# A change to a kernel

A Trainium2 kernel in raw Bass. Each change is traced through the code before it is run; then its result is given, and at the end why.

## The inputs

From the reference program:

~~~python
kernel_name = 'mk_perceiver_d2_seqx_r4_71cb23'
~~~

The reference program's inputs, by name, type and shape:

~~~text
x: float32 [2, 256, 256]
ctx_512: float32 [2, 4096, 128]
L0_xattn_Wq: float32 [256, 256]
L0_xattn_Wkv: float32 [512, 128]
L0_xattn_Wo: float32 [256, 256]
L0_attn_conv_w: float32 [256, 1, 4]
L0_attn_conv_b: float32 [256]
L0_attn_A: float32 [256, 16]
L0_attn_Bp_w: float32 [16, 256]
L0_attn_Bp_b: float32 [16]
L0_attn_Cp_w: float32 [16, 256]
L0_attn_Cp_b: float32 [16]
L0_attn_D: float32 [256]
L0_attn_gate_w: float32 [256, 256]
L0_attn_gate_b: float32 [256]
L0_attn_out_w: float32 [256, 256]
L0_attn_out_b: float32 [256]
L0_attn_ln_g: float32 [256]
L0_attn_ln_b: float32 [256]
L0_ffn_w_freq_real: float32 [256, 256]
L0_ffn_w_freq_imag: float32 [256, 256]
L0_ffn_bias: float32 [256]
L1_xattn_Wq: float32 [256, 256]
L1_xattn_bq: float32 [256]
L1_xattn_Wk: float32 [128, 256]
L1_xattn_bk: float32 [256]
L1_xattn_Wv: float32 [128, 256]
L1_xattn_bv: float32 [256]
L1_attn_wq: float32 [256, 256]
L1_attn_bq: float32 [256]
L1_attn_wk: float32 [256, 256]
L1_attn_bk: float32 [256]
L1_attn_wv: float32 [256, 256]
L1_attn_bv: float32 [256]
L1_attn_wo: float32 [256, 256]
L1_attn_bo: float32 [256]
L1_ffn_W1: float32 [8, 1024, 256]
L1_ffn_W2: float32 [8, 256, 1024]
L1_ffn_Wr: float32 [8, 256]
~~~

## The kernel

This version passes the check below. Parts that the changes do not touch are left out, as marked.

~~~python
from contextlib import ExitStack
import numpy as np
import concourse.bass as bass
from concourse import mybir
F32 = mybir.dt.float32
F32R = mybir.dt.float32r
U32 = mybir.dt.uint32
ALU = mybir.AluOpType
ACT = mybir.ActivationFunctionType
AX = mybir.AxisListType
P = 128
B, L, D = 2, 256, 256
T = B * L
NT = T // P
QT = L // P
KF = D // P
S, LAT = 4096, 128
H, DH = 16, 16
SCALE = DH ** -0.5
EPS = 1e-5
NST, TAPS = 16, 4
E, F = 8, 1024
# ... lines 23 to 25 left out
GH = 4
NG = B * H // GH
KT = S // P
CK = 1024
NC = S // CK
PK = 512
NPC = B * S // PK
RB = 3 * DH
RS = 2 * RB
VW = GH * (DH + 1)
# ... lines 36 to 43 stand in the diff
    ctx = ExitStack()
    with ctx:
        def sb(name, shape, dt=F32):
            return ctx.enter_context(nc.sbuf_tensor(name, shape, dt))
        def sem(name):
            return ctx.enter_context(nc.semaphore(name))
        ps = ctx.enter_context(nc.psum_tensor("ps", [P, 8, 512], F32))
        k_stack = sb("k_stack", [P, 2, 2, S], F32R)
        qm_stack = sb("qm_stack", [P, 2, 2, 2 * L], F32R)
        qe_stack = sb("qe_stack", [P, 2, 2, 2 * L], F32R)
        k_hi = sb("k_hi", [P, 2, 2, PK], F32R)
        k_lo = sb("k_lo", [P, 2, 2, PK], F32R)
# ... lines 56 to 61 left out
        q_hi = k_stack[:, 1, 0, 0:2 * T].rearrange("p (c t) -> p c t", c=2)
        q_lo = k_stack[:, 1, 0, 2 * T:4 * T].rearrange("p (c t) -> p c t", c=2)
# ... lines 64 to 66 left out
        xnT = sb("xnT", [P, KF, T])
# ... lines 68 to 70 left out
        rstd = sb("rstd", [P, NT])
# ... lines 72 to 92 stand in the diff
        OB, LG, LB, FB, BV1, BV5, BO5, BQ5R = range(len(ROWS))
# ... lines 94 to 105 left out
        probs = carve(PRING, 512)
        o_raw = carve(NG + 1, L)
# ... lines 108 to 113 stand in the diff
        uf = carve(2, KF, D)
        assert off[0] <= 2 * KT * VW + PRING * 512 + (NG + 1) * L
        off[0] = 2 * KT * VW + PRING * 512 + (NG + 1) * L
# ... lines 117 to 163 left out
        oT5 = carve(KF, T)
# ... lines 165 to 186 left out
        iota5, iota6 = iota_t[:, :], iota_t[:, 0:E]
        umask3 = sb("umask3", [HU, H, TOPU])
        umask = sb("umask", [HU, 8])
# ... lines 190 to 197 stand in the diff
            if name not in sems:
                sems[name] = ctx.enter_context(nc.semaphore(name))
            return sems[name]
        block = ctx.enter_context(nc.Block())
        def f32(v):
            return v.bitcast(F32)
        def scaled_rows(v, n):
            return v.unsqueeze(1).to_broadcast([P, n, D])
        @block.sync
        def _(sp):
            for par in range(2):
                sp.sem_inc(s(f"st_out{par}"), CRED)
            sp.dma_start(X[:, :, :], a["x"].rearrange("(j p) f -> p j f", p=P)).then_inc(s("x_in"), 16)
            sp.dma_start(w_kv[:, :], a["wkvT"]).then_inc(s("w0_in"), 16)
# ... lines 212 to 273 stand in the diff
                    sp.wait_ge(s("mx_ready"), (g + 1) * UNITS)
                    load_q(qm_stack, "qm_in", g + 2, par)
                    for c in range(NC):
                        sp.wait_ge(s("s_ready"), 2 * KT * g + 2 * (KT // NC) * (c + 1))
                        load_k(g + 2, par, c)
                    load_q(qe_stack, "qe_in", g + 2, par)
                    sp.wait_ge(s("pv_done"), KT * (g + 1) + 2)
                    load_v(g + 2, par)
            for b in range(B):
                if b == 0:
                    sp.wait_ge(s("y2_ready"), 1)
                else:
                    sp.wait_ge(s("oc_ready"), 1)
                sp.dma_start(ctxT, a["ctxT"][:, b * S:(b + 1) * S]).then_inc(s("c4_in"), 16)
                sp.dma_start(ctxN, a["ctx"][b].rearrange("(k p) l -> p k l", p=P)).then_inc(s("c4_in"), 16)
# ... lines 289 to 293 left out
            sp.wait_ge(s("a5_done"), 1)
            for e in range(2):
                load_expert(e, e)
            with sp.Fori(0, E // 2 - 1) as i:
                for par in range(2):
                    sp.wait_ge(s("y_ready"), NT * (2 * i + par + 1) + NT)
                    load_expert(2 * i + par + 2, par)
            sp.wait_ge(s("x_done"), 1)
            sp.dma_start(a["out"].rearrange("(j p) f -> p j f", p=P), X[:, :, :]).then_inc(s("out_done"), 16)
            sp.wait_ge(s("out_done"), 16)
        @block.gpsimd
        def _(pool):
            steps = [0]
            def step(ins):
                steps[0] += 1
                ins.then_inc(s("pool_step"), 1)
                pool.wait_ge(s("pool_step"), steps[0])
# ... lines 311 to 315 left out
            onezero(ident[:, :], [(ALU.is_equal, 0, [[-1, P]], 1)])
# ... lines 317 to 331 stand in the diff
            step(pool.memset(head_ones, 1.0))
            hv = head_ones.rearrange("p (g c) -> p g c", g=4)
            step(pool.affine_select(out=hv, in_=hv, compare_op=ALU.is_equal, fill=0.0, base=-DH,
# ... lines 335 to 346 left out
            onezero(bd5[:, :, :].rearrange("p c (h u) -> p c h u", u=TOPU),
                    [(ALU.is_ge, 0, [[P, KF], [-DH, H], [0, TOPU]], 1),
# ... lines 349 to 357 stand in the diff
                for c in range(KF):
# ... lines 359 to 368 left out
            for k in range(16):
# ... lines 370 to 374 left out
                pool.tensor_tensor(qm5[:, k % 4, :, :], q.unsqueeze(1).to_broadcast([P, 4, P]),
                                   head_mask[:, 4 * (hq % 2):4 * (hq % 2) + 4].unsqueeze(2).to_broadcast([P, 4, P]),
# ... lines 377 to 445 stand in the diff
                        act.wait_ge(s("s_ready"), 2 * KT * g + 2 * st + bk + 1)
                        act.wait_ge(s("pv_done"), KT * g + st + 1)
# ... lines 448 to 458 stand in the diff
                    exp_pass(2 * i + par, par)
            for par in range(2):
# ... lines 461 to 473 stand in the diff
            for c in range(KF):
                act.wait_ge(s("gate_mm"), c + 1)
                act.activation(gate[:, c, :], ps[:, c, :], ACT.Silu, bias=vecs[:, GB, c:c + 1]
                               ).then_inc(s("gate_ready"), 1)
            for n in range(NST):
# ... lines 479 to 481 left out
                act.activation(c_bc[:, n % 2, :], ps[:, 2 + n % 2, :], ACT.Copy).then_inc(s("c_bc_ready"), 1)
# ... lines 483 to 529 left out
        def _(pe):
            def mm(out, lhsT, rhs, start=True, stop=True):
                return pe.matmul(out, lhsT, rhs, start=start, stop=stop, skip_group_check=True)
            pe.sem_inc(s("pv_done"), 2)
            pe.sem_inc(s("y_ready"), NT)
            def transpose_xn(k):
                pe.wait_ge(s("ln_xn"), TURNS[k])
                for c in range(KF):
                    for j in range(NT):
                        ins = pe.transpose(ps[:, 6 + c, j * P:(j + 1) * P], xn[:, j, c * P:(c + 1) * P], ident[:, :])
# ... lines 540 to 553 stand in the diff
                    n = 0
                    for wi, ti in terms[r]:
                        for c in range(KF):
                            ins = mm(ps[:, r, m * D:(m + 1) * D], wf[:, wi, c, m * P:(m + 1) * P], dft[:, ti, c, :],
# ... lines 558 to 563 stand in the diff
                for r in range(2):
                    for c in range(KF):
                        ins = mm(ps[:, 2, m * D:(m + 1) * D], dft[:, 3 + r, c, m * P:(m + 1) * P], uf[:, r, c, :],
# ... lines 567 to 595 stand in the diff
                q0 = (j % 2) * L + qt * P
                for hf in range(2):
                    k0 = c * CK + hf * 512
                    ins = mm(ps[:, 2 * (un % 2) + hf, :], qm_stack[0:RS, par, j // 2, q0:q0 + P],
                             k_stack[0:RS, par, j // 2, k0:k0 + 512])
                ins.then_inc(s("mx_ready"), 1)
            def grp(g, par):
                if isinstance(g, int):
                    return g // 2 + 1
                return loads[0]
            loads = [None]
            def max_turn(g):
                pe.wait_ge(s("nm_ready"), g + 1)
                for c in range(8):
                    ins = mm(ps[0:1, c // 4, (c % 4) * P:(c % 4 + 1) * P], nm_t[:, c:c + 1], ident_r[:, :])
# ... lines 611 to 617 stand in the diff
                    for ab in range(2):
                        ins = mm(ps[:, 4 + bk, ab * L:(ab + 1) * L],
                                 k_stack[0:RS + 1, par, bk, st * P:(st + 1) * P],
                                 qe_stack[0:RS + 1, par, bk, ab * L:(ab + 1) * L])
                    ins.then_inc(s("s_ready"), 1)
            def values(g, par, st):
                if st == 0:
                    pe.wait_ge(s(f"vs_in{par}"), 16 * grp(g, par))
# ... lines 626 to 632 left out
            def units_at(st):
                lo = min(UNITS, (st * UNITS + 27) // 28)
                hi = min(UNITS, ((st + 1) * UNITS + 27) // 28)
                return range(lo, hi)
            def group_pass(g, par, following, load_now, load_next):
                for st in range(KT):
# ... lines 639 to 644 left out
                    if following:
                        loads[0] = load_next
                        for un in units_at(st):
                            max_unit(g + 1, 1 - par, un)
                            if un == UNITS - 1:
# ... lines 650 to 661 stand in the diff
                group_pass(2 * i, 0, True, i + 1, i + 1)
                group_pass(2 * i + 1, 1, True, i + 1, i + 2)
            group_pass(NG - 2, 0, True, NG // 2, NG // 2)
            group_pass(NG - 1, 1, False, NG // 2, NG // 2)
            pe.wait_ge(s("o_evac"), NG + 2)
            pe.wait_ge(s("masks_ready"), 1)
            for g in range(NG):
                if g >= 2:
                    pe.wait_ge(s("o_norm"), g - 1)
                mm(ps[:, g % 2, 0:L], head_ones, o_raw[:, g + 1, :]).then_inc(s("o_sums"), 1)
            pe.wait_ge(s("wo_in"), 16 * GH)
            for j in range(NT):
                b = j // QT
                pe.wait_ge(s("o_norm"), 4 * (b + 1))
                for g in range(4):
                    ins = mm(ps[:, 2 + j // 2, (j % 2) * D:(j % 2 + 1) * D], o_n[:, 4 * b + g, (j % 2) * P:(j % 2 + 1) * P],
# ... lines 678 to 684 stand in the diff
                ins.then_inc(s("gate_mm"), 1)
# ... lines 686 to 691 left out
            def add_states(n):
                for c in range(KF):
                    k = KF * n + c
                    pe.wait_ge(s("hc_ready"), k + 1)
                    mm(ps[:, 4 + c, :], ident[:, :], hc[:, k % 4, :], n == 0, n == NST - 1).then_inc(s("hc_used"), 1)
            for n in range(NST):
                if n >= 2:
                    pe.wait_ge(s("b_used"), n - 1)
                mm(ps[:, n % 2, :], sel_n[:, n:n + 1].to_broadcast([64, P]), bc_hl[:, :]).then_inc(s("b_ready"), 1)
# ... lines 701 to 714 left out
            for j in range(NT):
                for c in range(KF):
                    ins = mm(ps[:, j // 2, (j % 2) * D:(j % 2 + 1) * D], xnT[:, c, j * P:(j + 1) * P], m_dft[:, c, :],
# ... lines 718 to 724 stand in the diff
                ins.then_inc(s("q1_mm"), 1)
# ... lines 726 to 735 left out
            for b in range(B):
# ... lines 737 to 780 left out
                for qt in range(QT):
# ... lines 782 to 798 stand in the diff
            for k in range(16):
# ... lines 800 to 848 left out
                ins.then_inc(s("oT5_mm"), 1)
# ... lines 850 to 860 stand in the diff
            ins.then_inc(s("r_mm"), 1)
            pe.wait_ge(s("r_copied"), 1)
            with pe.Fori(0, E // 2) as i:
# ... lines 864 to 881 left out
        def _(dve):
            steps = [0]
            def step(ins):
# ... lines 885 to 891 stand in the diff
                return ps[:, bank:bank + 2, :].rearrange("p a (b d) -> p (a b) d", d=D)
            def layernorm(k, src, transposed=True):
# ... lines 894 to 909 left out
# ... lines 910 to 917 stand in the diff
                dve.tensor_tensor(q_lo[:, c, :], ps[:, 4 + c, :], f32(q_hi[:, c, :]), ALU.subtract
                                  ).then_inc(s("q_lo_ready"), 1)
            dve.wait_ge(s("m_mm"), 1)
# ... lines 921 to 938 stand in the diff
                    dve.wait_ge(s("mx_ready"), UNITS * g + un + 1)
                    dve.tensor_reduce(mxp[:, 2 * j + qt, c:c + 1],
                                      ps[:, 2 * (un % 2):2 * (un % 2) + 2, :].rearrange("p a b -> p (a b)"),
                                      AX.X, ALU.max).then_inc(s("mx_used"), 1)
                dve.wait_ge(s("mx_used"), UNITS * (g + 1) + 2)
                dve.tensor_reduce(nm_t[:, :], mxp, AX.X, ALU.max, negate=True).then_inc(s("nm_ready"), 1)
# ... lines 945 to 951 stand in the diff
            max_pass(NG - 1, 1)
            for g in range(NG):
# ... lines 954 to 960 left out
            for c in range(KF):
                step(dve.memset(xpad[:, c, :, 0:TAPS - 1], 0.0))
            dve.wait_ge(s("ln_tr"), 2)
# ... lines 964 to 971 stand in the diff
                step(dve.tensor_scalar(cv, xpad[:, c, :, 0:L], conv_w[:, c, 0:1], vecs[:, CB, c:c + 1],
                                       ALU.mult, ALU.add))
                for t in range(1, TAPS):
# ... lines 975 to 1008 left out
            for c in range(KF):
                step(dve.scalar_tensor_tensor(yT[:, c, :], u[:, c, :], vecs[:, DD, c:c + 1], ps[:, 4 + c, :],
# ... lines 1011 to 1017 stand in the diff
            layernorm(2, xn, transposed=False)
            step(dve.tensor_tensor(xn[:, :, :], xn[:, :, :], scaled_rows(rows[:, LG, :], NT), ALU.mult))
# ... lines 1020 to 1036 left out
            for b in range(B):
# ... lines 1038 to 1047 left out
                dve.tensor_tensor(nm4f.unsqueeze(2), qb, mx4[:, :, 5:6], ALU.subtract).then_inc(s("nm4_cols"), 1)
# ... lines 1049 to 1123 left out
            dve.sem_inc(s("a5_done"), 1)
# ... lines 1125 to 1127 left out
            dve.tensor_copy(r6.rearrange("p a b -> p (a b)"), ps[:, 4, 0:NT * E]).then_inc(s("r_copied"), 1)
            dve.wait_ge(s("r_copied"), 1)
            step(dve.tensor_reduce(c6[:, :, 0:1], r6, AX.X, ALU.max))
            dve.tensor_tensor(r6, r6, c6[:, :, 0:1].to_broadcast([P, NT, E]), ALU.subtract).then_inc(s("r_ready"), 1)
# ... lines 1132 to 1159 left out
            dve.wait_ge(s("y_used"), NT * E + NT)
            dve.sem_inc(s("x_done"), 1)
_LAYOUT = {
    "x": ("x", lambda v: v.reshape(T, D)),
    "ctx": ("ctx_512", lambda v: v),
    "ctxT": ("ctx_512", lambda v: v.transpose(2, 0, 1).reshape(LAT, B * S)),
# ... lines 1166 to 1191 stand in the diff
    w = 2 * np.pi * ((k[:, None] * k[None, :]) % D) / D
    c, sn = np.cos(w), np.sin(w)
    return np.stack([c, sn, -sn, c / D, sn / D]).astype(np.float32)
def kernel(**inputs):
# ... lines 1196 to 1198 left out
    arrays, a = {}, {}
    for name, (source, layout) in _LAYOUT.items():
        arrays[f"in_{name}"] = np.ascontiguousarray(layout(np.asarray(inputs[source])))
# ... lines 1202 to 1207 stand in the diff
    a["out"] = nc.dram_tensor("out", (T, D), F32, kind="ExternalOutput").ap()
# ... lines 1209 to 1211 left out
~~~

## The check

Each version is built for the chip and then run in the instruction-level simulator with its race detector on. The run must end, and the outputs must be finite and agree with the reference within bounds. A version can fail by a data race, a semaphore race, a deadlock, NaN or inf, wrong values, a read of memory that it has not written, or a refusal by the build. The simulator fills memory that was never written with NaN and refuses most reads of bytes that still belong to an earlier tile.

## Change 1, to the kernel above

~~~diff
--- before.py
+++ after.py
@@ -36,8 +36,13 @@
 UNITS = 32
 PRING = 4
 TURNS = {0: 1, 1: 2, 3: 3, 4: 4, 5: 5, 6: 6}
-CRED = 16 * 12
+CRED = 16 * 3
+LOADQ, LOADK = 16 * 6, 16 * 3
 VECS = ("L0_attn_conv_b", "L0_attn_D", "L0_attn_gate_b", "L1_xattn_bq", "L1_xattn_bk", "L1_attn_bq", "L1_attn_bk")
+PACK = (("L0_attn_gate_w", D), ("L0_attn_out_w", D), ("L0_attn_Bp_w", NST), ("L0_attn_Cp_w", NST), ("L0_attn_Bp_w", NST),
+        ("L0_attn_Cp_w", NST), ("L1_xattn_Wq", D), ("L1_xattn_Wk", LAT), ("L1_attn_wq", D), ("L1_attn_wk", D),
+        ("L1_attn_wv", D), ("L1_attn_wo", D), ("L1_ffn_Wr", E), ("L0_attn_conv_w", TAPS), ("L0_attn_A", NST))
+AS_IS = ("L1_xattn_Wq", "L0_attn_conv_w", "L0_attn_A")
 ROWS = ("L0_attn_out_b", "L0_attn_ln_g", "L0_attn_ln_b", "L0_ffn_bias", "L1_xattn_bv", "L1_attn_bv", "L1_attn_bo",
         "L1_attn_bq")
 def perceiver(nc, a):
@@ -72,21 +77,22 @@
         w_a = sb("w_a", [P, KF, D])
         w_kv = sb("w_kv", [P, 2 * D])
         w_o = sb("w_o", [P, NG // B, D])
-        w_gate = sb("w_gate", [P, KF, D])
-        w_out = sb("w_out", [P, KF, D])
-        bc_w = sb("bc_w", [P, KF, 64])
+        w_all = sb("w_all", [P, KF, sum(n for _, n in PACK)])
+        col = [0]
+        def packed(*names):
+            n = sum(w for _, w in names)
+            v = w_all[:, :, col[0]:col[0] + n]
+            col[0] += n
+            return v
+        w_gate, w_out, bc_w, w_q1, w_k1 = (packed(*PACK[i:j]) for i, j in ((0, 1), (1, 2), (2, 6), (6, 7), (7, 8)))
+        w5 = [packed(PACK[i]) for i in range(8, 12)]
+        w_r, conv_w, a_log = (packed(PACK[i]) for i in range(12, 15))
         bc_b = sb("bc_b", [64, 1])
-        conv_w = sb("conv_w", [P, KF, TAPS])
         vecs = sb("vecs", [P, len(VECS), KF])
-        a_log = sb("a_log", [P, KF, NST])
         a_dec = sb("a_dec", [P, KF, NST])
         rows = sb("rows", [P, len(ROWS), D])
         m_dft = sb("m_dft", [P, KF, D])
-        w_q1 = sb("w_q1", [P, KF, D])
-        w_k1 = sb("w_k1", [P, KF, LAT])
         w_v1 = sb("w_v1", [P, D])
-        w5 = sb("w5", [P, 4, KF, D])
-        w_r = sb("w_r", [P, KF, E])
         head_mask = sb("head_mask", [P, 8])
         arena = sb("arena", [P, 13568])
         CB, DD, GB, BQ1, BK1, BQ5, BK5 = range(len(VECS))
@@ -108,6 +114,7 @@
         cx = carve(2, PK)
         v_stage = carve(2, NG // B, PK // P, VW)
         mxp = carve(8, NC)
+        k_full = probs.rearrange("p (r k) f -> p r k f", k=2)
         off[0] = 0
         dft = carve(5, KF, D)
         wf = carve(2, KF, D)
@@ -190,8 +197,8 @@
         sel_e = sb("sel_e", [2 * H, B, HU])
         bd5 = sb("bd5", [P, KF, HU])
         bdT5 = sb("bdT5", [HU, D])
-        qd = nc.dram_tensor("q_parts", [NG, 2, GH * DH, L], F32, kind="Internal").ap()
-        kd = nc.dram_tensor("k_parts", [NG, 2, GH * DH, S], F32, kind="Internal").ap()
+        qd = nc.dram_tensor("q_parts", [2, NG, GH * DH, L], F32, kind="Internal").ap()
+        kd = nc.dram_tensor("k_parts", [2, NG, GH * DH, S], F32, kind="Internal").ap()
         vd = nc.dram_tensor("v_parts", [NG, P, KT, VW], F32, kind="Internal").ap()
         sems = {}
         def s(name):
@@ -212,62 +219,73 @@
             sp.dma_start(w_a[:, :, :], a["wqT"].rearrange("(c p) n -> p c n", p=P)).then_inc(s("w0_in"), 16)
             for n in range(2):
                 sp.dma_start(cx[:, n, :], a["ctxT"][:, n * PK:(n + 1) * PK]).then_inc(s(f"cx_in{n}"), 16)
-            sp.wait_ge(s("q_hi_ready"), KF)
-            sp.wait_ge(s("q_lo_ready"), KF)
-            for g in range(NG):
-                b, c, r = g // 4, (g % 4) // 2, 64 * (g % 2)
-                for i, part in enumerate((q_hi, q_lo)):
-                    sp.dma_start(qd[g, i], f32(part[r:r + 64, c, b * L:(b + 1) * L])).then_inc(s("q_out"), 16)
             def load_ctx(n, par):
                 sp.dma_start(cx[:, par, :], a["ctxT"][:, bass.ds(n * PK, PK)]).then_inc(s(f"cx_in{par}"), 16)
             def store_parts(b, nb, n, par):
-                sp.wait_ge(s("kl_done"), 2 * n + 2 + 4)
-                sp.wait_ge(s("v_done"), 2 * n + 2 + 4)
-                for g in range(4):
-                    for i, part in enumerate((k_hi, k_lo)):
-                        sp.dma_start(kd[b * 4 + g, i, :, bass.ds(nb * PK, PK)],
-                                     f32(part[64 * (g % 2):64 * (g % 2) + 64, par, g // 2, :])
-                                     ).then_inc(s(f"st_out{par}"), 16)
-                for g in range(4):
-                    sp.dma_start(vd[b * 4 + g, :, bass.ds(nb * 4, 4), :],
-                                 v_stage[:, par, g, :, :]).then_inc(s(f"st_out{par}"), 16)
-            for b in range(B):
-                with sp.Fori(0, 4 if b == 0 else 3) as i:
-                    for par in range(2):
-                        n = (i + 4 * b) * 2 + par
-                        sp.wait_ge(s("kv_ready"), 4 * n + 4)
-                        load_ctx(n + 2, par)
-                        store_parts(b, i * 2 + par, n, par)
-            for par in range(2):
-                store_parts(1, 6 + par, NPC - 2 + par, par)
+                sp.wait_ge(s("kl_done"), 2 * n + 2)
+                sp.wait_ge(s("v_done"), 2 * n + 2 + 2)
+                for i, part in enumerate((k_hi, k_lo)):
+                    sp.dma_start(kd[i, 4 * b:4 * b + 4, :, bass.ds(nb * PK, PK)].rearrange(
+                        "(c g) r k -> (g r) c k", g=2), f32(part[:, par, :, :])).then_inc(s(f"st_out{par}"), 16)
+                sp.dma_start(vd[4 * b:4 * b + 4, :, bass.ds(nb * 4, 4), :].rearrange("g p k v -> p g k v"),
+                             v_stage[:, par, :, :, :]).then_inc(s(f"st_out{par}"), 16)
             def load_q(buf, name, g, par):
                 for ab in range(2):
                     for blk, hl in enumerate((0, 0, 1)):
-                        r = ab * RB + blk * DH
-                        src = qd[bass.ds(g, 1), hl].rearrange("g (r a d) q -> d (g r) a q", a=2, d=DH)[:, :, ab, :]
+                        r = blk * 2 * DH + ab * DH
+                        src = qd[hl, bass.ds(g, 1)].rearrange("g (r a d) q -> d (g r) a q", a=2, d=DH)[:, :, ab, :]
                         sp.dma_start(f32(buf[r:r + DH, par, :, ab * L:(ab + 1) * L]), src).then_inc(s(f"{name}{par}"), 16)
             def load_k(g, par, c):
-                for ab in range(2):
-                    for blk, hl in enumerate((0, 1, 0)):
-                        r = ab * RB + blk * DH
-                        src = kd[bass.ds(g, 1), hl, :, c * CK:(c + 1) * CK].rearrange(
-                            "g (r a d) k -> d (g r) a k", a=2, d=DH)[:, :, ab, :]
-                        sp.dma_start(f32(k_stack[r:r + DH, par, :, c * CK:(c + 1) * CK]), src
-                                     ).then_inc(s(f"ks_in{par}{c}"), 16)
+                for blk, hl in enumerate((0, 1, 0)):
+                    src = kd[hl, bass.ds(g, 1), :, c * CK:(c + 1) * CK].rearrange("g (r d) k -> d (g r) k", d=2 * DH)
+                    sp.dma_start(f32(k_stack[blk * 2 * DH:(blk + 1) * 2 * DH, par, :, c * CK:(c + 1) * CK]), src
+                                 ).then_inc(s(f"ks_in{par}{c}"), 16)
             def load_v(g, par):
                 sp.dma_start(v_grp[:, par, :, :], vd[bass.ds(g, 1)].rearrange("g p k v -> p (g k) v")
                              ).then_inc(s(f"vs_in{par}"), 16)
-            sp.wait_ge(s("q_out"), 16 * 2 * NG)
+            def chunk_traffic(b, nb, par, last=False):
+                n = b * NPC // B + nb
+                if not last:
+                    sp.wait_ge(s("kv_ready"), 4 * n + 4)
+                    load_ctx(n + 2, par)
+                store_parts(b, nb, n, par)
+            for i in range(NC):
+                for par in range(2):
+                    chunk_traffic(0, 2 * i + par, par)
+                if i >= 1:
+                    for par in range(2):
+                        sp.wait_ge(s(f"st_out{par}"), 16 * 3 * i + CRED)
+                    load_k(0, 0, i - 1)
+            sp.wait_ge(s("q_hi_ready"), KF)
+            sp.wait_ge(s("q_lo_ready"), KF)
+            for i, part in enumerate((q_hi, q_lo)):
+                for b in range(B):
+                    sp.dma_start(qd[i, 4 * b:4 * b + 4].rearrange("(c g) r q -> (g r) c q", g=2),
+                                 f32(part[:, :, b * L:(b + 1) * L])).then_inc(s("q_out"), 16)
             for par in range(2):
-                sp.wait_ge(s(f"st_out{par}"), 16 * 12 * NPC // 2 + CRED)
+                sp.wait_ge(s(f"st_out{par}"), 16 * 3 * NC + CRED)
+            load_k(0, 0, NC - 1)
+            sp.wait_ge(s("q_out"), 16 * 2 * B)
             sp.wait_ge(s("q_zero"), 2)
+            load_q(qm_stack, "qm_in", 0, 0)
             sp.wait_ge(s("dft_done"), 1)
-            for g in range(2):
-                load_q(qm_stack, "qm_in", g, g)
-                for c in range(NC):
-                    load_k(g, g, c)
-                load_q(qe_stack, "qe_in", g, g)
-                load_v(g, g)
+            for i in range(NC):
+                for par in range(2):
+                    chunk_traffic(1, 2 * i + par, par, last=i == NC - 1)
+                if i == 0:
+                    load_q(qe_stack, "qe_in", 0, 0)
+                    load_v(0, 0)
+                elif i == 1:
+                    load_q(qm_stack, "qm_in", 1, 1)
+                    load_k(1, 1, 0)
+                elif i == 2:
+                    for c in range(1, NC):
+                        load_k(1, 1, c)
+                else:
+                    load_q(qe_stack, "qe_in", 1, 1)
+                    load_v(1, 1)
+            for par in range(2):
+                sp.wait_ge(s(f"st_out{par}"), 16 * 3 * NPC // 2 + CRED)
             with sp.Fori(0, NG // 2 - 1) as i:
                 for par in range(2):
                     g = i * 2 + par
@@ -317,15 +335,15 @@
             step(pool.memset(f32(ident_r[:, :]), 1.0))
             step(pool.affine_select(out=ident_r[:, :], in_=f32(ident_r[:, :]), compare_op=ALU.is_equal, fill=0.0,
                                     base=0, pattern=[[-1, P]], channel_multiplier=1))
-            pool.memset(f32(qm_stack[:, :, :, :]), 0.0).then_inc(s("q_zero"), 1)
-            pool.wait_ge(s("q_zero"), 1)
-            pool.memset(f32(qe_stack[:, :, :, :]), 0.0).then_inc(s("q_zero"), 1)
-            pool.wait_ge(s("q_zero"), 2)
-            step(pool.memset(v_stage, 1.0))
-            pool.memset(f32(k_stack[RS:RS + 1, 0, :, :]), 1.0).then_inc(s("ones_rows"), 1)
-            pool.wait_ge(s("ones_rows"), 1)
-            step(pool.memset(w_o[:, :, :], 0.0))
-            pool.sem_inc(s("pool_ready"), 1)
+            with pool.Fori(0, NPC // 2) as i:
+                for par in range(2):
+                    n = 2 * i + par
+                    for k in range(2):
+                        pool.wait_ge(s("k_copied"), 2 * n + k + 2)
+                        pool.wait_ge(s(f"st_out{par}"), CRED * (i + 1))
+                        pool.tensor_tensor(k_lo[:, par, k, :], k_full[:, par, k, :], f32(k_hi[:, par, k, :]),
+                                           ALU.subtract).then_inc(s("kl_done"), 1)
+            pool.wait_ge(s("wo_zero"), 1)
             for j in range(GH):
                 pool.dma_start(w_o[32 * j:32 * j + DH, :, :],
                                a["woT"].rearrange("(g j d) o -> j d g o", j=GH, d=DH)[j]).then_inc(s("wo_in"), 16)
@@ -349,9 +367,6 @@
                      (ALU.is_ge, DH - 1, [[-P, KF], [DH, H], [0, TOPU]], -1)])
             onezero(bdT5[:, :].rearrange("p (h d) -> p h d", d=DH),
                     [(ALU.is_ge, 0, [[-TOPU, H], [0, DH]], 1), (ALU.is_ge, TOPU - 1, [[TOPU, H], [0, DH]], -1)])
-            pool.wait_ge(s("q_out"), 16 * 2 * NG)
-            pool.memset(f32(k_stack[RS:RS + 1, 1, :, :]), 1.0).then_inc(s("ones_rows"), 1)
-            pool.wait_ge(s("ones_rows"), 2)
             pool.sem_inc(s("masks_ready"), 1)
             k = 0
             for n in range(NST):
@@ -377,69 +392,52 @@
                                    ALU.mult).then_inc(s("qm5_ready"), 1)
         @block.scalar
         def _(act):
-            act.sem_inc(s("v_done"), 4)
+            act.sem_inc(s("v_done"), 2)
+            act.sem_inc(s("k_copied"), 1)
             act.sem_inc(s("p_ready"), 2)
             act.sem_inc(s("o_evac"), 1)
             act.sem_inc(s("hs_ready"), 4)
+            act.dma_start(wf[:, :, :, :], a["freqT"].rearrange("m (c p) n -> p m c n", p=P)).then_inc(s("dft_in"), 16)
             act.dma_start(dft[:, :, :, :], a["dft"].rearrange("m (c p) n -> p m c n", p=P)).then_inc(s("dft_in"), 16)
-            act.dma_start(wf[:, 0, :, :], a["frT"].rearrange("(c p) n -> p c n", p=P)).then_inc(s("dft_in"), 16)
-            act.dma_start(wf[:, 1, :, :], a["fiT"].rearrange("(c p) n -> p c n", p=P)).then_inc(s("dft_in"), 16)
+            act.dma_start(w_all[:, :, :], a["packed"].rearrange("(c p) n -> p c n", p=P)).then_inc(s("w_in"), 16)
+            act.dma_start(w_v1[:, :], a["wv1"]).then_inc(s("w_in"), 16)
+            act.dma_start(bc_b[:, :], a["bc_b"]).then_inc(s("w_in"), 16)
+            act.dma_start(vecs[:, :, :], a["vecs"]).then_inc(s("w_in"), 16)
+            act.dma_start(rows[:, :, :], a["rows"].unsqueeze(0).to_broadcast([P, len(ROWS), D])
+                          ).then_inc(s("w_in"), 16)
             def std(k):
                 act.wait_ge(s("ln_var"), k + 1)
                 act.activation(sd[:, :], mv[:, :, 1], ACT.Sqrt).then_inc(s("ln_sd"), 1)
             def xnT_0(k):
                 act.wait_ge(s("ln_tr"), TURNS[k])
                 act.activation(xnT[:, 0, :], ps[:, 6, :], ACT.Copy).then_inc(s("lnT_a"), 1)
+            def project_out(lo, hi):
+                with act.Fori(lo, hi) as i:
+                    for par in range(2):
+                        n = 2 * i + par
+                        act.wait_ge(s(f"st_out{par}"), CRED * (i + 1))
+                        for k in range(2):
+                            act.wait_ge(s("kv_ready"), 4 * n + k + 1)
+                            act.activation(k_hi[:, par, k, :], ps[:, 4 + k, :], ACT.Copy)
+                            act.activation(k_full[:, par, k, :], ps[:, 4 + k, :], ACT.Copy).then_inc(s("k_copied"), 1)
+                        for k in range(2):
+                            act.wait_ge(s("kv_ready"), 4 * n + k + 3)
+                            for kk in range(2):
+                                dst = v_stage[:, par, :, 2 * k + kk, :].rearrange("p g (j v) -> p g j v", v=DH + 1)
+                                src = ps[:, 6 + k, kk * D:(kk + 1) * D].rearrange("p (g j v) -> p g j v", g=4, j=GH)
+                                ins = act.activation(dst[:, :, :, 0:DH], src, ACT.Copy)
+                            ins.then_inc(s("v_done"), 1)
+            act.wait_ge(s("v_ones"), 1)
+            project_out(0, NPC // 4)
+            act.wait_ge(s("uf_ready"), 1)
+            act.activation(uf[:, :, :, :].rearrange("p a b c -> p (a b c)"),
+                           ps[:, 0:2, :].rearrange("p a b -> p (a b)"), ACT.Copy).then_inc(s("uf_done"), 1)
             std(0)
             xnT_0(0)
-            for name, dst, src in (
-                    ("w2_in", w_gate[:, :, :], a["gateT"].rearrange("(c p) n -> p c n", p=P)),
-                    ("w2_in", w_out[:, :, :], a["outT"].rearrange("(c p) n -> p c n", p=P)),
-                    ("w2_in", bc_w[:, :, 0:16], a["bpT"].rearrange("(c p) n -> p c n", p=P)),
-                    ("w2_in", bc_w[:, :, 16:32], a["cpT"].rearrange("(c p) n -> p c n", p=P)),
-                    ("w2_in", bc_w[:, :, 32:48], a["bpT"].rearrange("(c p) n -> p c n", p=P)),
-                    ("w2_in", bc_w[:, :, 48:64], a["cpT"].rearrange("(c p) n -> p c n", p=P)),
-                    ("w2_in", bc_b[0:16, :], a["bpb"].rearrange("(n o) -> n o", o=1)),
-                    ("w2_in", bc_b[16:32, :], a["cpb"].rearrange("(n o) -> n o", o=1)),
-                    ("w2_in", bc_b[32:48, :], a["bpb"].rearrange("(n o) -> n o", o=1)),
-                    ("w2_in", bc_b[48:64, :], a["cpb"].rearrange("(n o) -> n o", o=1)),
-                    ("w2_in", conv_w[:, :, :], a["conv_w"].rearrange("(c p) k -> p c k", p=P)),
-                    ("w2_in", a_log[:, :, :], a["a_log"].rearrange("(c p) n -> p c n", p=P)),
-                    ("w4_in", w_q1[:, :, :], a["wq1"].rearrange("(c p) n -> p c n", p=P)),
-                    ("w4_in", w_k1[:, :, :], a["wk1T"].rearrange("(c p) n -> p c n", p=P)),
-                    ("w4_in", w_v1[:, :], a["wv1"]),
-                    ("w5_in", w5[:, 0, :, :], a["wq5T"].rearrange("(c p) n -> p c n", p=P)),
-                    ("w5_in", w5[:, 1, :, :], a["wk5T"].rearrange("(c p) n -> p c n", p=P)),
-                    ("w5_in", w5[:, 2, :, :], a["wv5T"].rearrange("(c p) n -> p c n", p=P)),
-                    ("w5_in", w5[:, 3, :, :], a["wo5T"].rearrange("(c p) n -> p c n", p=P)),
-                    ("w6_in", w_r[:, :, :], a["wrT"].rearrange("(c p) n -> p c n", p=P))):
-                act.dma_start(dst, src).then_inc(s(name), 16)
-            act.dma_start(vecs[:, :, :], a["vecs"]).then_inc(s("vec_in"), 16)
-            act.dma_start(rows[:, :, :], a["rows"].unsqueeze(0).to_broadcast([P, len(ROWS), D])
-                          ).then_inc(s("row_in"), 16)
             for c in range(KF):
                 act.wait_ge(s("q_ready"), c + 1)
                 act.activation(q_hi[:, c, :], ps[:, 4 + c, :], ACT.Copy).then_inc(s("q_hi_ready"), 1)
-            act.wait_ge(s("uf_ready"), 1)
-            act.activation(uf[:, :, :, :].rearrange("p a b c -> p (a b c)"),
-                           ps[:, 0:2, :].rearrange("p a b -> p (a b)"), ACT.Copy).then_inc(s("uf_done"), 1)
-            with act.Fori(0, NPC // 2) as i:
-                for par in range(2):
-                    n = 2 * i + par
-                    for k in range(2):
-                        act.wait_ge(s("kv_ready"), 4 * n + k + 1)
-                        act.wait_ge(s(f"st_out{par}"), CRED * (i + 1))
-                        act.activation(k_hi[:, par, k, :], ps[:, 4 * par + k, :], ACT.Copy).then_inc(s("kh_done"), 1)
-                    for k in range(2):
-                        act.wait_ge(s("kv_ready"), 4 * n + k + 3)
-                        if k == 0 and par == 0:
-                            act.wait_ge(s("pool_ready"), 1)
-                        for kk in range(2):
-                            dst = v_stage[:, par, :, 2 * k + kk, :].rearrange("p g (j v) -> p g j v", v=DH + 1)
-                            src = ps[:, 4 * par + 2 + k, kk * D:(kk + 1) * D].rearrange(
-                                "p (g j v) -> p g j v", g=4, j=GH)
-                            ins = act.activation(dst[:, :, :, 0:DH], src, ACT.Copy)
-                        ins.then_inc(s("v_done"), 1)
+            project_out(NPC // 4, NPC // 2)
             def exp_pass(g, par):
                 for st in range(KT):
                     for bk in range(2):
@@ -448,11 +446,10 @@
                         act.activation(probs[:, (2 * st + bk) % PRING, :], ps[:, 4 + bk, :], ACT.Exp,
                                        scale=SCALE).then_inc(s("p_ready"), 1)
                     if st == 2:
-                        if isinstance(g, int) or par == 0:
-                            pass
                         act.wait_ge(s("pv_done"), KT * g + 2)
                         act.activation(o_raw[:, bass.ds(g, 1), :], ps[:, 7 - par, 0:L].unsqueeze(1),
                                        ACT.Copy).then_inc(s("o_evac"), 1)
+            act.wait_ge(s("kl_done"), 2 * NPC)
             act.wait_ge(s("pv_zero"), 1)
             with act.Fori(0, NG // 2 - 1) as i:
                 for par in range(2):
@@ -461,13 +458,12 @@
                 exp_pass(NG - 2 + par, par)
             act.wait_ge(s("pv_done"), KT * NG + 2)
             act.activation(o_raw[:, NG, :], ps[:, 7, 0:L], ACT.Copy).then_inc(s("o_evac"), 1)
-            act.wait_ge(s("w2_in"), 16 * 12)
+            act.wait_ge(s("w_in"), 16 * 5)
             act.activation(a_dec[:, :, :], a_log[:, :, :], ACT.Exp).then_inc(s("act_step"), 1)
             act.wait_ge(s("act_step"), 1)
             act.activation(a_dec[:, :, :], a_dec[:, :, :], ACT.Exp, scale=-1.0).then_inc(s("a_dec_ready"), 1)
             std(1)
             xnT_0(1)
-            act.wait_ge(s("vec_in"), 16)
             for c in range(KF):
                 act.wait_ge(s("conv_ready"), c + 1)
                 act.activation(u[:, c, :], conv[:, c, :], ACT.Silu).then_inc(s("u_ready"), 1)
@@ -540,14 +536,23 @@
                 ins.then_inc(s("ln_tr"), 1)
                 pe.wait_ge(s("lnT_a"), TURNS[k])
                 pe.wait_ge(s("lnT_d"), TURNS[k])
-            pe.wait_ge(s("pool_step"), 2)
-            transpose_xn(0)
-            pe.wait_ge(s("w0_in"), 32)
-            for m in range(KF):
-                for c in range(KF):
-                    ins = mm(ps[:, 4 + m, :], w_a[:, c, m * P:(m + 1) * P], xnT[:, c, :], c == 0, c == KF - 1)
-                ins.then_inc(s("q_ready"), 1)
-            pe.wait_ge(s("dft_in"), 48)
+            def project(par, i):
+                n = 2 * i + par
+                pe.wait_ge(s(f"cx_in{par}"), 16 * (i + 1))
+                for m in range(2):
+                    pe.wait_ge(s("k_copied"), 2 * n + m)
+                    mm(ps[:, 4 + m, :], w_kv[:, m * P:(m + 1) * P], cx[:, par, :]).then_inc(s("kv_ready"), 1)
+                for m in range(2):
+                    pe.wait_ge(s("v_done"), 2 * n + m + 1)
+                    for kk in range(2):
+                        t = 2 * m + kk
+                        ins = mm(ps[:, 6 + m, kk * D:(kk + 1) * D], cx[:, par, t * P:(t + 1) * P], w_kv[:, D:2 * D])
+                    ins.then_inc(s("kv_ready"), 1)
+            pe.wait_ge(s("w0_in"), 16)
+            with pe.Fori(0, NPC // 4) as i:
+                for par in range(2):
+                    project(par, i)
+            pe.wait_ge(s("dft_in"), 32)
             terms = (((0, 0), (1, 2)), ((0, 1), (1, 0)))
             for r in range(2):
                 for m in range(KF):
@@ -558,6 +563,15 @@
                                      n == 0, n == 3)
                             n += 1
             ins.then_inc(s("uf_ready"), 1)
+            pe.wait_ge(s("pool_step"), 2)
+            pe.wait_ge(s("v_done"), NPC + 2)
+            pe.wait_ge(s("k_copied"), NPC + 1)
+            transpose_xn(0)
+            pe.wait_ge(s("w0_in"), 32)
+            for m in range(KF):
+                for c in range(KF):
+                    ins = mm(ps[:, 4 + m, :], w_a[:, c, m * P:(m + 1) * P], xnT[:, c, :], c == 0, c == KF - 1)
+                ins.then_inc(s("q_ready"), 1)
             pe.wait_ge(s("uf_done"), 1)
             for m in range(KF):
                 n = 0
@@ -567,29 +581,14 @@
                                  n == 0, n == 3)
                         n += 1
             ins.then_inc(s("m_mm"), 1)
-            pe.wait_ge(s("m_ready"), 1)
             pe.wait_ge(s("q_hi_ready"), KF)
             pe.wait_ge(s("q_lo_ready"), KF)
-            with pe.Fori(0, NPC // 2) as i:
-                for par in range(2):
-                    n = 2 * i + par
-                    pe.wait_ge(s(f"cx_in{par}"), 16 * (i + 1))
-                    for m in range(2):
-                        pe.wait_ge(s("kl_done"), 2 * n + m + 1)
-                        mm(ps[:, 4 * par + m, :], w_kv[:, m * P:(m + 1) * P], cx[:, par, :]).then_inc(s("kv_ready"), 1)
-                    for m in range(2):
-                        pe.wait_ge(s("v_done"), 2 * n + m + 1)
-                        for kk in range(2):
-                            t = 2 * m + kk
-                            ins = mm(ps[:, 4 * par + 2 + m, kk * D:(kk + 1) * D], cx[:, par, t * P:(t + 1) * P],
-                                     w_kv[:, D:2 * D])
-                        ins.then_inc(s("kv_ready"), 1)
             def max_unit(g, par, un):
                 c, j, qt = un // 8, (un % 8) // 2, un % 2
                 if un == 0:
-                    pe.wait_ge(s(f"qm_in{par}"), 96 * grp(g, par))
+                    pe.wait_ge(s(f"qm_in{par}"), LOADQ * grp(g, par))
                 if un % 8 == 0:
-                    pe.wait_ge(s(f"ks_in{par}{c}"), 96 * grp(g, par))
+                    pe.wait_ge(s(f"ks_in{par}{c}"), LOADK * grp(g, par))
                 if un == 0 and not (isinstance(g, int) and g == 0):
                     pe.wait_ge(s("nm_row"), g)
                 pe.wait_ge(s("mx_used"), UNITS * g + un + 1)
@@ -611,7 +610,7 @@
                 ins.then_inc(s("nmt_ready"), 1)
             def scores(g, par, st):
                 if st == 0:
-                    pe.wait_ge(s(f"qe_in{par}"), 96 * grp(g, par))
+                    pe.wait_ge(s(f"qe_in{par}"), LOADQ * grp(g, par))
                     pe.wait_ge(s("nm_row"), g + 1)
                 for bk in range(2):
                     pe.wait_ge(s("p_ready"), 2 * KT * g + 2 * st + bk + 1)
@@ -650,12 +649,16 @@
                                 max_turn(g + 1)
                     loads[0] = load_now
                     values(g, par, st)
-            pe.wait_ge(s("kl_done"), 2 * NPC + 4)
-            pe.wait_ge(s("v_done"), 2 * NPC + 4)
+            for n in range(NPC // 2):
+                project(n % 2, (NPC // 2 + n) // 2)
+                if n == 0:
+                    pe.wait_ge(s("m_ready"), 1)
+                for un in range(n * UNITS // (NPC // 2), (n + 1) * UNITS // (NPC // 2)):
+                    max_unit(0, 0, un)
+            pe.wait_ge(s("k_copied"), 2 * NPC + 1)
+            pe.wait_ge(s("v_done"), 2 * NPC + 2)
             pe.wait_ge(s("pv_zero"), 1)
             pe.wait_ge(s("ones_rows"), 2)
-            for un in range(UNITS):
-                max_unit(0, 0, un)
             max_turn(0)
             scores(0, 0, 0)
             with pe.Fori(0, NG // 2 - 1) as i:
@@ -678,7 +681,7 @@
                              w_o[:, g, :], g == 0, g == 3)
             ins.then_inc(s("y1_ready"), 1)
             transpose_xn(1)
-            pe.wait_ge(s("w2_in"), 16 * 12)
+            pe.wait_ge(s("w_in"), 16 * 5)
             for m in range(KF):
                 for c in range(KF):
                     ins = mm(ps[:, m, :], w_gate[:, c, m * P:(m + 1) * P], xnT[:, c, :], c == 0, c == KF - 1)
@@ -718,7 +721,6 @@
                              c == 0, c == KF - 1)
             ins.then_inc(s("y3_ready"), 1)
             transpose_xn(4)
-            pe.wait_ge(s("w4_in"), 48)
             for m in range(KF):
                 for c in range(KF):
                     ins = mm(ps[:, m, :], w_q1[:, c, m * P:(m + 1) * P], xnT[:, c, :], c == 0, c == KF - 1)
@@ -782,17 +784,16 @@
                     ins = mm(ps[:, 2, qt * D:(qt + 1) * D], ocT[:, qt * P:(qt + 1) * P], w_v1[:, :])
                 ins.then_inc(s("y4_ready"), 1)
             transpose_xn(5)
-            pe.wait_ge(s("w5_in"), 64)
             for w in range(2):
                 for m in range(KF):
                     for c in range(KF):
-                        ins = mm(ps[:, 2 * w + m, :], w5[:, w, c, m * P:(m + 1) * P], xnT[:, c, :], c == 0, c == KF - 1)
+                        ins = mm(ps[:, 2 * w + m, :], w5[w][:, c, m * P:(m + 1) * P], xnT[:, c, :], c == 0, c == KF - 1)
                     ins.then_inc(s("qk5_mm"), 1)
             for w in range(2):
                 for j in range(NT):
                     for c in range(KF):
                         ins = mm(ps[:, 4 + 2 * w + j // 2, (j % 2) * D:(j % 2 + 1) * D], xnT[:, c, j * P:(j + 1) * P],
-                                 w5[:, 2 * w, c, :], c == 0, c == KF - 1)
+                                 w5[2 * w][:, c, :], c == 0, c == KF - 1)
                 ins.then_inc(s("qv5_mm"), 1)
             pe.wait_ge(s("k5_ready"), 1)
             pe.wait_ge(s("qv5_ready"), 2)
@@ -850,11 +851,10 @@
             pe.wait_ge(s("oT5_ready"), 1)
             for j in range(NT):
                 for c in range(KF):
-                    ins = mm(ps[:, 2 + j // 2, (j % 2) * D:(j % 2 + 1) * D], oT5[:, c, j * P:(j + 1) * P], w5[:, 3, c, :],
+                    ins = mm(ps[:, 2 + j // 2, (j % 2) * D:(j % 2 + 1) * D], oT5[:, c, j * P:(j + 1) * P], w5[3][:, c, :],
                              c == 0, c == KF - 1)
             ins.then_inc(s("y5_ready"), 1)
             transpose_xn(6)
-            pe.wait_ge(s("w6_in"), 16)
             for j in range(NT):
                 for c in range(KF):
                     ins = mm(ps[:, 4, E * j:E * (j + 1)], xnT[:, c, j * P:(j + 1) * P], w_r[:, c, :], c == 0, c == KF - 1)
@@ -885,7 +885,6 @@
                 steps[0] += 1
                 ins.then_inc(s("dve_step"), 1)
                 dve.wait_ge(s("dve_step"), steps[0])
-            dve.sem_inc(s("kl_done"), 4)
             dve.sem_inc(s("mx_used"), 2)
             dve.sem_inc(s("y_used"), NT)
             def tiles(bank):
@@ -910,8 +909,13 @@
             def xnT_1(k):
                 dve.wait_ge(s("ln_tr"), TURNS[k])
                 dve.tensor_copy(xnT[:, 1, :], ps[:, 7, :]).then_inc(s("lnT_d"), 1)
+            dve.memset(v_stage, 1.0).then_inc(s("v_ones"), 1)
             dve.wait_ge(s("x_in"), 16)
             layernorm(0, X)
+            dve.memset(f32(qm_stack[:, :, :, :]), 0.0).then_inc(s("q_zero"), 1)
+            dve.memset(f32(qe_stack[:, :, :, :]), 0.0).then_inc(s("q_zero"), 1)
+            dve.memset(f32(k_stack[RS:RS + 1, 0, :, :]), 1.0).then_inc(s("ones_rows"), 1)
+            dve.memset(w_o[:, :, :], 0.0).then_inc(s("wo_zero"), 1)
             xnT_1(0)
             for c in range(KF):
                 dve.wait_ge(s("q_hi_ready"), c + 1)
@@ -921,18 +925,6 @@
             dve.tensor_copy(m_dft[:, :, :].rearrange("p a b -> p (a b)"), ps[:, 2, :]).then_inc(s("m_ready"), 1)
             dve.wait_ge(s("m_ready"), 1)
             dve.sem_inc(s("dft_done"), 1)
-            with dve.Fori(0, NPC // 2) as i:
-                for par in range(2):
-                    n = 2 * i + par
-                    for k in range(2):
-                        dve.wait_ge(s("kh_done"), 2 * n + k + 1)
-                        dve.wait_ge(s(f"st_out{par}"), CRED * (i + 1))
-                        dve.tensor_tensor(k_lo[:, par, k, :], ps[:, 4 * par + k, :], f32(k_hi[:, par, k, :]),
-                                          ALU.subtract).then_inc(s("kl_done"), 1)
-            dve.wait_ge(s("kv_ready"), 4 * NPC)
-            dve.wait_ge(s("v_done"), 2 * NPC + 4)
-            dve.wait_ge(s("kl_done"), 2 * NPC + 4)
-            dve.memset(ps[:, 6:8, 0:L], 0.0).then_inc(s("pv_zero"), 1)
             def max_pass(g, par):
                 for un in range(UNITS):
                     c, j, qt = un // 8, (un % 8) // 2, un % 2
@@ -945,7 +937,11 @@
                 dve.wait_ge(s("nmt_ready"), g + 1)
                 dve.tensor_copy(qe_stack[RS:RS + 1, par, :, :], ps[0:1, 0:2, :]).then_inc(s("nm_row"), 1)
             dve.wait_ge(s("q_zero"), 2)
+            dve.wait_ge(s("q_out"), 16 * 2 * B)
+            dve.memset(f32(k_stack[RS:RS + 1, 1, :, :]), 1.0).then_inc(s("ones_rows"), 1)
             max_pass(0, 0)
+            dve.wait_ge(s("v_done"), 2 * NPC + 2)
+            dve.memset(ps[:, 6:8, 0:L], 0.0).then_inc(s("pv_zero"), 1)
             with dve.Fori(0, NG // 2 - 1) as i:
                 for par in range(2):
                     max_pass(2 * i + par + 1, 1 - par)
@@ -964,8 +960,7 @@
             xnT_1(1)
             dve.wait_ge(s("lnT_d"), 2)
             dve.wait_ge(s("lnT_a"), 2)
-            dve.wait_ge(s("w2_in"), 16 * 12)
-            dve.wait_ge(s("vec_in"), 16)
+            dve.wait_ge(s("w_in"), 16 * 5)
             for c in range(KF):
                 step(dve.tensor_copy(xpad[:, c, :, TAPS - 1:], xnT[:, c, :].rearrange("p (b l) -> p b l", b=B)))
                 cv = conv[:, c, :].rearrange("p (b l) -> p b l", b=B)
@@ -1011,7 +1006,6 @@
                                               ALU.mult, ALU.add))
                 ins = dve.tensor_tensor(yT[:, c, :], yT[:, c, :], gate[:, c, :], ALU.mult)
             ins.then_inc(s("yT_ready"), 1)
-            dve.wait_ge(s("row_in"), 16)
             step(dve.tensor_tensor(xn[:, :, :], xn[:, :, :], scaled_rows(rows[:, OB, :], NT), ALU.add))
             dve.wait_ge(s("y2_ready"), 1)
             step(dve.tensor_tensor(xn[:, :, :], xn[:, :, :], tiles(6), ALU.add))
@@ -1166,26 +1160,9 @@
     "wqT": ("L0_xattn_Wq", lambda v: v.T),
     "wkvT": ("L0_xattn_Wkv", lambda v: v.T),
     "woT": ("L0_xattn_Wo", lambda v: v.T),
-    "conv_w": ("L0_attn_conv_w", lambda v: v.reshape(D, TAPS)),
-    "a_log": ("L0_attn_A", lambda v: v),
-    "bpT": ("L0_attn_Bp_w", lambda v: v.T),
-    "bpb": ("L0_attn_Bp_b", lambda v: v),
-    "cpT": ("L0_attn_Cp_w", lambda v: v.T),
-    "cpb": ("L0_attn_Cp_b", lambda v: v),
-    "gateT": ("L0_attn_gate_w", lambda v: v.T),
-    "outT": ("L0_attn_out_w", lambda v: v.T),
-    "frT": ("L0_ffn_w_freq_real", lambda v: v.T),
-    "fiT": ("L0_ffn_w_freq_imag", lambda v: v.T),
-    "wq1": ("L1_xattn_Wq", lambda v: v),
-    "wk1T": ("L1_xattn_Wk", lambda v: v.T),
     "wv1": ("L1_xattn_Wv", lambda v: v),
-    "wq5T": ("L1_attn_wq", lambda v: v.T),
-    "wk5T": ("L1_attn_wk", lambda v: v.T),
-    "wv5T": ("L1_attn_wv", lambda v: v.T),
-    "wo5T": ("L1_attn_wo", lambda v: v.T),
     "w1T": ("L1_ffn_W1", lambda v: v.transpose(0, 2, 1)),
     "w2T": ("L1_ffn_W2", lambda v: v.transpose(0, 2, 1)),
-    "wrT": ("L1_ffn_Wr", lambda v: v.T),
 }
 def dft_tables():
     k = np.arange(D)
@@ -1202,6 +1179,12 @@
     arrays["in_vecs"] = np.ascontiguousarray(
         np.stack([np.asarray(inputs[n]).reshape(KF, P).T for n in VECS], axis=1))
     arrays["in_rows"] = np.stack([np.asarray(inputs[n]) for n in ROWS])
+    arrays["in_packed"] = np.concatenate(
+        [v.reshape(D, n) if name in AS_IS else v.T for name, n, v in
+         ((name, n, np.asarray(inputs[name])) for name, n in PACK)], axis=1)
+    arrays["in_bc_b"] = np.concatenate([np.asarray(inputs["L0_attn_Bp_b"]), np.asarray(inputs["L0_attn_Cp_b"])] * 2
+                                       ).reshape(4 * NST, 1)
+    arrays["in_freqT"] = np.stack([np.asarray(inputs["L0_ffn_w_freq_real"]).T, np.asarray(inputs["L0_ffn_w_freq_imag"]).T])
     arrays["in_dft"] = dft_tables()
     for name, v in arrays.items():
         a[name[3:]] = nc.dram_tensor(name, v.shape, mybir.dt.from_np(v.dtype), kind="ExternalInput").ap()
~~~

### Trace

1. The hunks in order.
- Constants: `CRED` 192→48, `LOADQ`=96, `LOADK`=48, `PACK`.
- Buffers: `w_all` replaces the separate weight tiles. `k_full` is a view of `probs`. `qd`/`kd` have their first two dims swapped.
- Sync queue: merged q/k/v stores, `load_k` of 3 DMAs, chunk traffic interleaved with group loads; `st_out*`, `q_out`, `ks_in*`, `qm_in*`.
- Pool: the memsets leave; it takes the `k_lo` subtract from `k_full` (`k_copied`, `kl_done`).
- Scalar: packed loads on `w_in`; `project_out` in two halves around `uf`, std, `xnT_0` and `q_hi`.
- PE: `project` on banks 4-7; eight chunks, then DFT and q, then eight chunks with `max_unit(0, 0, un)` between them. The waits on `pv_zero` and `ones_rows` stay before `max_turn(0)`.
- Vector: takes the memsets; the `k_lo` loop leaves; the `pv_zero` memset moves behind `max_pass(0, 0)`.
- Host: packed arrays.

2. Packed weights. The widths are 256, 256, four times 16, 256, 128, four times 256, 8, 4 and 16. The slices `(0,1),(1,2),(2,6),(6,7),(7,8)`, then 8..11, then 12..14 follow that order. Five DMAs increment `w_in`, and the waits ask for `16 * 5`, the full total. `bc_b` is concatenated twice, giving 64 rows. The later `w4_in`, `w5_in` and `w6_in` waits were removed, but the PE queue has passed `w_in` at `16 * 5` before those uses. This closes.

3. Stack layout. Q rows are now `blk * 32 + ab * 16`. The K load puts `(r d)` with d=32 at rows `blk * 32`, so row a·16+d inside a block agrees with q. Q parts (0,0,1) meet k parts (0,1,0). The merged store `"(c g) r k -> (g r) c k"` sends partition 64g+r, column block c, to group 2c+g, which is the old mapping. This closes.

4. Store credit. Is the sync wait `16 * 3 * i + CRED` exact while a later store is in flight? Each chunk issues 3 DMAs, 48 counts. Store i+1 of a parity waits for `kl_done` at 2n+2, and Pool's subtract for that chunk first waits for `st_out{par}` at `CRED * (i + 1)`, which means i stores complete. The in-flight store therefore cannot fill the count of an older one. At i=1 the wait is 96: credit plus one complete store per parity, covering chunks 0 and 1, the 1024 columns of `load_k(0, 0, 0)`. This closes.

5. The `project` counts. `k_copied` starts at 1. At n=0, m=0 PE needs 0; at n=1, m=0 it needs 2, which is the copy of n=0, k=0. Pool's `2 * n + k + 2` is reached by the same copy it reads. `v_done` starts at 2; at n=1, m=0 PE needs 3, the evacuation of n=0, k=0. Before `transpose_xn(0)` takes banks 6 and 7, PE waits for `v_done` 18 = 2+16 and `k_copied` 17 = 1+16, so all eight chunks are out. This closes.

6. Second half, chunks 8 to 15, four max units after each. Unit 0 needs `qm_in0` 96 and `ks_in00` 48, and the sync queue issues both before `chunk_traffic(1, 0, 0)`. Chunk 8's context was loaded at n=6. Bank 2 holds the m_dft product until `m_ready`, which PE waits for at n=0 before the units. `mx_used` starts at 2, so units 0 and 1 pass and unit 2 waits for Vector's first reduction. Vector gets there after `q_out` 64, which the sync queue earns before `dft_done` is needed. PE can therefore reach unit 31.

7. `k_full` against `uf`. In the printed sizes `dft` takes 2560 columns, `wf` 1024 and `uf` 1024, so `uf` is 3584 to 4608. The assert's sum suggests `v_grp` at 0 to 4352 and `probs` from 4352; the `v_grp` carve is left out. If so, `uf` covers `k_full[:, 0, 0, 0:256]`. Scalar writes `uf` after `uf_ready`. Does anything order Pool's read for n=6 before it? Scalar's last store wait, `st_out1` at 192, covers chunks 1, 3 and 5, whose stores ask for `kl_done` 12; the read in question is count 13. PE's `k_copied` and `v_done` waits do not involve Pool. No printed wait orders the pair. It is a possible race, resting on an unprinted offset.

8. `pv_zero`. Vector now runs:
`max_pass(0, 0)`
`dve.wait_ge(s("v_done"), 2 * NPC + 2)`
`dve.memset(ps[:, 6:8, 0:L], 0.0).then_inc(s("pv_zero"), 1)`.
What does `max_pass` need in order to return? After the 32 reductions it increments `nm_ready`. It then executes, at the body's indentation and using the parameter g, `dve.wait_ge(s("nmt_ready"), g + 1)`, and copies the row into `qe_stack` with `nm_row`. For g=0 it therefore needs `nmt_ready` at 1.

9. Who raises `nmt_ready`? The printed producer is the end of `max_turn`: `ins.then_inc(s("nmt_ready"), 1)` on PE. The first call is `max_turn(0)`. Just before it PE executes `pe.wait_ge(s("k_copied"), 2 * NPC + 1)`, `pe.wait_ge(s("v_done"), 2 * NPC + 2)`, `pe.wait_ge(s("pv_zero"), 1)` and `pe.wait_ge(s("ones_rows"), 2)`. The values `k_copied` 33 and `v_done` 34 are reached. `pv_zero` is still 0: its earlier increment, placed ahead of `max_pass`, was deleted, and the only printed one now follows `max_pass(0, 0)`.

10. Could another path break the cycle? PE stands at `pv_zero` >= 1 with all units issued. Vector stands at `nmt_ready` >= 1 inside the first `max_pass`. Pool raises neither in any printed line. Scalar itself waits for `pv_zero` before its first `exp_pass`. The sync queue finishes its chunk traffic and then waits for later groups. The Trainium skill's overview says each engine has its own instruction stream and synchronises only through semaphores, so neither stream can skip its wait. In the old order the memset ran before `max_pass`, so PE passed.

11. Remaining places. Vector's `ones_rows` memset of `k_stack[RS:RS + 1, 1]` follows `q_out` 64, so the aliased `q_hi`/`q_lo` are already stored. Scalar's `kl_done` wait of 32 orders Pool's last `k_full` reads before `probs` is written. Pool's `wo_zero` comes from Vector after `layernorm(0, X)`, whose std comes from Scalar after its first half; Pool is not needed for that beyond the first-half subtracts. These close.

12. Weighing. The `pv_zero`/`nmt_ready` cycle holds on every schedule and lies wholly in printed lines. The `uf` overlap comes earlier in time, but it depends on a left-out carve and on how the detector treats a pair that timing probably keeps apart. The forecast is a hang at the first group's `max_turn`, with a data race as the alternative first report.

Verdict before the run: it deadlocks (chance of passing: 3 in 100).

### Result

The version failed with a semaphore race.

~~~text
SemaphoreRace: PE (I-2348) waits for semaphore $103 w0_in >= 16, which can be met by SP (I-55) (incremented it to 16) and also by SP (I-56) (incremented it to 32): on hardware the wait may pass after either.
~~~

## Trying a fix

The message says PE's wait for `w0_in` at 16 can be met by either SP DMA: `w_kv` raises it by 16, `w_a` by another 16. With both DMAs in flight on one semaphore, early engine completions of `w_a` can fill the count, so the change's early wait before `project` does not prove that `w_kv` landed. The repair must count both loads: 32. That needs no extra semaphore.

The trace's steps 8 to 10 also find a certain deadlock hidden behind this: PE asks for `pv_zero` before `max_turn(0)`, which Vector needs first. That wait can stand after `max_turn(0)`, still ahead of `values`. Step 7's likely overlap of `uf` with `k_full` needs Pool's eight chunks of subtracts finished before Scalar writes `uf`: `kl_done` at 16, which is `NPC`. No other printed partial wait on shared DMA counts was found.

~~~diff
--- before.py
+++ after.py
@@ -431,4 +431,5 @@
             project_out(0, NPC // 4)
             act.wait_ge(s("uf_ready"), 1)
+            act.wait_ge(s("kl_done"), NPC)
             act.activation(uf[:, :, :, :].rearrange("p a b c -> p (a b c)"),
                            ps[:, 0:2, :].rearrange("p a b -> p (a b)"), ACT.Copy).then_inc(s("uf_done"), 1)
@@ -549,5 +550,5 @@
                         ins = mm(ps[:, 6 + m, kk * D:(kk + 1) * D], cx[:, par, t * P:(t + 1) * P], w_kv[:, D:2 * D])
                     ins.then_inc(s("kv_ready"), 1)
-            pe.wait_ge(s("w0_in"), 16)
+            pe.wait_ge(s("w0_in"), 32)
             with pe.Fori(0, NPC // 4) as i:
                 for par in range(2):
@@ -658,7 +659,7 @@
             pe.wait_ge(s("k_copied"), 2 * NPC + 1)
             pe.wait_ge(s("v_done"), 2 * NPC + 2)
-            pe.wait_ge(s("pv_zero"), 1)
             pe.wait_ge(s("ones_rows"), 2)
             max_turn(0)
+            pe.wait_ge(s("pv_zero"), 1)
             scores(0, 0, 0)
             with pe.Fori(0, NG // 2 - 1) as i:
~~~

At 32 both `w0_in` loads are counted, so neither can stand in for the other. `max_turn(0)` now lets Vector finish `max_pass(0, 0)` and raise `pv_zero` before PE accumulates values. Pool can reach `kl_done` 16 without Scalar's second half, and its 17th increment needs a later copy, so that wait neither blocks nor races. The risk left is an alias in the left-out carves. Chance of passing: 77 in 100.

The patched version passed the check.

The patched version passed; it was not run on a chip. It cures the `w0_in` fault but over-orders: the first `project` also waits for `w_a`, which it does not read. The try's "must count both loads" is too strong: a semaphore of its own for `w_kv` would also have mended the wait. `kl_done` at `NPC` rests on left-out carves, and 13 would cover the suspected read. No run tested the `pv_zero` or `kl_done` hunk alone. "No other printed partial wait" is false: the `CRED * (i + 1)` waits on `st_out` are partial, but safely ordered.

## Why change 1 failed

The Trainium skill's DMA page gives the rule that decides the case: completion is not FIFO per issuing engine, and two DMAs in flight on one semaphore can fill a count before the first has fully landed. Before the change PE waited only for the full total, which needs both loads. By that page a chip could be harmed too: the projection matmuls could read parts of `w_kv` not yet written. That harm was not run.

The trace in hindsight. No step visited the deciding line. Step 1 leaves `w0_in` out of its PE entry, and step 5 starts counting inside `project`, just past the new wait. The trace never asked which of the two loads a count of 16 stands for. The later `pe.wait_ge(s("w0_in"), 32)` showed that it was a partial count. Step 4 tested `st_out` for exactly this hazard, but the test was not repeated for `w0_in`.

The cycle of steps 8 to 10 follows from the printed lines, but PE meets the `w0_in` wait first, and no run showed the hang. Step 12 and the verdict, which name the hang as the first failure and a data race as the only alternative, were therefore wrong about the report. The patched version breaks the cycle by moving PE's `pv_zero` wait behind `max_turn(0)`, and it ran to the end. It also orders the pair of step 7; whether the two really overlap is still unproven, since the carve of `v_grp` is not printed and no run left that wait out after the first fault was mended.

To carry over. Where a wait asks for part of a DMA semaphore's total, list every DMA that increments that semaphore and may be in flight at the wait; if one that the wait does not mean can supply any of the count, the wait does not prove that the meant one landed.
